# A change to a kernel

A Trainium2 kernel in Tile for eight cores. Each change is traced through the code before it is run; then its result is given, and at the end why.

## The inputs

From the reference program:

~~~python
kernel_name = 'mk_adaln_d1_jaxref_r8_dc369e'
~~~

The reference program's inputs, by name, type and shape, before any split over the cores:

~~~text
L0_attn_x: bfloat16 [16, 256, 128]
L0_attn_WQ_w: bfloat16 [128, 128]
L0_attn_WQ_b: bfloat16 [128]
L0_attn_WK_w: bfloat16 [128, 128]
L0_attn_WK_b: bfloat16 [128]
L0_attn_WV_w: bfloat16 [128, 128]
L0_attn_WV_b: bfloat16 [128]
L0_attn_Wo_w: bfloat16 [128, 128]
L0_attn_Wo_b: bfloat16 [128]
L0_ffn_router_w: bfloat16 [8, 128]
L0_ffn_w_fc: bfloat16 [8, 128, 512]
L0_ffn_b_fc: bfloat16 [8, 512]
L0_ffn_w_proj: bfloat16 [8, 512, 128]
L0_ffn_b_proj: bfloat16 [8, 128]
L0_c: bfloat16 [16, 128]
L0_wmod: bfloat16 [128, 768]
~~~

## The kernel

This version passes the check below. Lines that stand in the diff are not repeated here, as marked.

~~~python
import numpy as np
from concourse import mybir
F32 = mybir.dt.float32
BF = mybir.dt.bfloat16
U32 = mybir.dt.uint32
I32 = mybir.dt.int32
AF = mybir.ActivationFunctionType
ALU = mybir.AluOpType
CORES = ("core_a", "core_b", "hbm")
def input_shard_spec():
    return {"L0_attn_x": (CORES, None, None), "L0_c": (CORES, None)}
def _consts():
    import ml_dtypes
    rmt = np.zeros((128, 128), np.float32)
    for e in range(128):
        h, d = divmod(e, 8)
        if d < 4:
            rmt[e, h * 8 + d + 4] = 1.0
        else:
            rmt[e, h * 8 + d - 4] = -1.0
    freq = 1.0 / 10000.0 ** (2.0 * np.arange(4, dtype=np.float32) / 8)
    ang = np.arange(256, dtype=np.float32)[:, None] * freq[None, :].astype(np.float32)
    cos, sin = np.cos(ang), np.sin(ang)
    d = np.arange(128) % 4
    bfc = np.concatenate([np.eye(128, dtype=np.float32), rmt, cos.T[d], sin.T[d]], 1).astype(ml_dtypes.bfloat16)
    head_in_tile = (np.arange(128) % 32) // 8
    hm = (head_in_tile[:, None] == np.arange(4)[None, :]).astype(np.float32)
    iota8 = np.tile(np.arange(8, dtype=np.float32)[None, :], (128, 2))
    f = np.concatenate([hm, iota8], 1).astype(np.float32)
    return np.ascontiguousarray(bfc), np.ascontiguousarray(f)
def kernel(tc, ins, outs):
    nc = tc.nc
    cb_np, cf_np = _consts()
    cb_d = nc.inline_tensor(cb_np, name="constb")
    cf_d = nc.inline_tensor(cf_np, name="constf")
    SPLIT = (0, 1, 2)
    JOINT = (3, 4, 5, 6, 7)
# ... lines 38 to 46 stand in the diff
        nc.vector.memset(tiny[:], 0.0)
        tiny2 = cp.tile([128, 1], F32, name="tiny2")
        nc.scalar.activation(tiny2[:], tiny[:], AF.Exp)
        x = cp.tile([128, 2, 2, 128], BF, name="x")
        xv = ins["L0_attn_x"].rearrange("b (p i) c -> p b (i c)", i=2)
        xd = x[:].rearrange("p b i c -> p b (i c)")
        ct = cp.tile([2, 128], BF, name="ct")
        cbt = cp.tile([128, 768], BF, name="cbt")
        wmod = cp.tile([128, 768], BF, name="wmod")
        wqk = cp.tile([128, 2, 128], BF, name="wqk")
        bqk2 = cp.tile([2, 128], BF, name="bqk2")
        bvo2 = cp.tile([2, 128], BF, name="bvo2")
        cft = cp.tile([128, 20], F32, name="cft")
        wv = cp.tile([128, 128], BF, name="wv")
        wo = cp.tile([128, 128], BF, name="wo")
        rw = cp.tile([8, 128], BF, name="rw")
        bfr = cp.tile([32, 128], BF, name="bfr")
        bpj = cp.tile([8, 128], BF, name="bpj")
        wfc = cp.tile([128, 8, 512], BF, name="wfc")
        wpj = cp.tile([128, 8, 4, 128], BF, name="wpj")
# ... lines 67 to 81 stand in the diff
        for h in range(2):
            nc.sync.dma_start(out=wfc[:, 4 * h : 4 * h + 4, :], in_=ins["L0_ffn_w_fc"][4 * h : 4 * h + 4].rearrange("e c h -> c e h"))
            nc.sync.dma_start(
# ... lines 85 to 98 stand in the diff
        )
# ... lines 100 to 109 stand in the diff
            y = wp.tile([128, 2], F32, name="lny")
            v = wp.tile([128, 2], F32, name="lnv")
            t = wp.tile([128, 2], F32, name="lnt")
            for i in range(2):
                nc.vector.bn_stats(out=st[:, i, :], in_=src[:, i, :])
            yield
            for i in range(2):
                nc.vector.bn_aggr(out=mv[:, i, :], in_=st[:, i, :])
            nc.vector.tensor_scalar(out=v[:], in0=mv[:, :, 1], scalar1=1e-5, scalar2=None, op0=ALU.add)
            yield
            nc.vector.tensor_scalar(
                out=y[:].bitcast(I32), in0=v[:].bitcast(I32), scalar1=-0.5, scalar2=float(0x5F3759DF), op0=ALU.mult, op1=ALU.add
            )
            yield
            for _ in range(2):
                nc.vector.tensor_tensor(out=t[:], in0=y[:], in1=y[:], op=ALU.mult)
                yield
                nc.vector.scalar_tensor_tensor(out=t[:], in0=t[:], scalar=-0.5, in1=v[:], op0=ALU.mult, op1=ALU.mult)
                yield
                nc.vector.scalar_tensor_tensor(out=y[:], in0=t[:], scalar=1.5, in1=y[:], op0=ALU.add, op1=ALU.mult)
                yield
            for i in range(2):
                nc.vector.tensor_scalar(
                    out=z[:, i, :], in0=src[:, i, :], scalar1=mv[:, i, 0:1], scalar2=y[:, i : i + 1], op0=ALU.subtract, op1=ALU.mult
                )
        def run(g, n=None):
            k = 0
            for _ in g:
# ... lines 138 to 143 stand in the diff
        nc.scalar.activation(th[:], pt[:], AF.Tanh, scale=0.5)
        z0 = wp.tile([128, 2, 128], BF, name="z")
        z1 = wp.tile([128, 2, 128], BF, name="z")
# ... lines 147 to 207 stand in the diff
        nc.vector.scalar_tensor_tensor(out=t2[:], in0=pk[:, 1, :], scalar=bqk[:, 3:4], in1=sinT, op0=ALU.add, op1=ALU.mult)
        nc.gpsimd.tensor_tensor(out=kT[:, 0, :], in0=t1[:], in1=t2[:], op=ALU.add)
        q2 = wp.tile([128, 2, 256], BF, name="q2")
        for r in range(2):
            nc.scalar.activation(q2[:, r, :], pq[:, r, :], AF.Identity, bias=bqk[:, 2 * r : 2 * r + 1])
        t1 = wp.tile([128, 256], BF, name="t1")
        t2 = wp.tile([128, 256], BF, name="t2")
        t3 = wp.tile([128, 256], BF, name="t3")
# ... lines 216 to 231 stand in the diff
        rwT = cp.tile([128, 8], BF, name="rwT")
# ... lines 233 to 319 stand in the diff
            nc.vector.reciprocal(rc[:], o[:, :, :, 8])
            on = wp.tile([128, 2, 16, 8], BF, name="on")
            nc.vector.tensor_tensor(
                out=on[:], in0=o[:, :, :, 0:8], in1=rc[:].unsqueeze(3).broadcast_to([128, 2, 16, 8]), op=ALU.mult,
            )
            yield
            p = pm.tile([128, 2, 128], BF, name="pA", tag="A")
# ... lines 327 to 333 stand in the diff
                nc.tensor.matmul(py[:, i, :], lhsT=oT[:, i:256:2], rhs=woT[:, b, :], start=True, stop=True)
            x1b = x1[:, bs, :]
            nc.vector.tensor_tensor(out=x1b, in0=py[:], in1=xb[:, b], op=ALU.add)
            z = wp.tile([128, 2, 128], BF, name="z")
            ln = layernorm(x1b, z)
            run(ln, 3)
            yield
            run(ln, 3)
            yield
            run(ln, 3)
            yield
            run(ln)
            yield
            p = pm.tile([128, 2, 128], BF, name="pA", tag="A")
            for i in range(2):
                nc.tensor.transpose(p[:, i, :], z[:, i, :], ident)
            nc.vector.tensor_scalar(
                out=h2T[:, bs, :], in0=p[:], scalar1=mod1[:, 1, b : b + 1], scalar2=mod[:, 3, b : b + 1], op0=ALU.mult, op1=ALU.add
            )
            yield
            pl = pm.tile([128, 2, 8], F32, name="pA", tag="A")
            for i in range(2):
                nc.tensor.matmul(pl[:, i, :], lhsT=h2T[:, 2 * b + i, :], rhs=rwT[:], start=True, stop=True)
            m8 = wp.tile([128, 2, 8], F32, name="m8")
# ... lines 358 to 387 stand in the diff
                nc.tensor.transpose(pc[:, i, :], cbb[:, i, :], ident)
            cT8 = wp.tile([8, 2, 128], BF, name="cT8")
            nc.vector.tensor_copy(cT8[:], pc[:])
            yield
            pa = pm.tile([128, 2, 128], F32, name="pA", tag="A")
            for i in range(2):
                nc.tensor.matmul(pa[:, i, :], lhsT=cT8[:, i, :], rhs=bpj[:], start=True, stop=True)
            nc.vector.tensor_copy(acc[:, bs, :], pa[:])
# ... lines 396 to 414 stand in the diff
            nc.scalar.activation(pT[:], s[:, :, 0:384].rearrange("p j (g q) -> p j g q", q=128), AF.Exp, scale=SC)
            nc.gpsimd.affine_select(
                out=pT[:, :, 0:2, :], in_=pT[:, :, 0:2, :], pattern=[[0, 2], [0, 2], [1, 128]], base=0, channel_multiplier=-1,
                compare_op=ALU.is_ge, fill=0.0,
            )
            pts[n] = pT
        def pv_mm(n):
            b, i, jp = n // 8, (n % 8) // 2, n % 2
            if n % 8 == 0:
                os_[b] = po.tile([128, 2, 16, 9], F32, name="o", tag="O")
                nc.tensor.matmul(
                    os_[b][:].rearrange("p i h d -> p (i h d)"), lhsT=ones[:], rhs=zero[:], start=True, stop=False, skip_group_check=True
                )
            o, pT = os_[b], pts.pop(n)
            for jj in range(2):
                h = 4 * (2 * jp + jj) + i
                for qt, g, kt in ((1, 2, 0), (0, 0, 0), (1, 1, 1)):
                    nc.tensor.matmul(
                        o[:, qt, h, :], lhsT=pT[:, jj, g, :], rhs=vaug[:, 2 * b + kt, h, :], start=False, stop=(g == 1), skip_group_check=True
                    )
        def chain(*gs):
            for g in gs:
                yield from g
# ... lines 438 to 458 stand in the diff
            n = nt * 128
            rhs = h2T[:, t0 : t0 + nt, :].rearrange("c t p -> c (t p)")
            per = 1024 // n
            f = pb.tile([128, per, n], F32, name="f", tag="S")
            for k in range(per):
                kk = per * half + k
                nc.tensor.matmul(f[:, k, :], lhsT=wfc[:, e, 128 * kk : 128 * kk + 128], rhs=rhs, start=True, stop=True)
            return f
        def halves(u):
            return units[u][2] // 2
        gs_ = {}
        def gelu(u, half, f):
            e, t0, nt = units[u]
            n = nt * 128
            per = 1024 // n
            if half == 0:
                gs_[u] = wp.tile([128, 4, n], BF, name=f"g{nt}", bufs=2)
            for k in range(per):
                kk = per * half + k
                nc.scalar.activation(gs_[u][:, kk, :], f[:, k, :], AF.Gelu_apprx_tanh, bias=bfc[:, 4 * e + kk : 4 * e + kk + 1])
# ... lines 479 to 485 stand in the diff
            for i in range(nt):
                t = t0 + i
                nc.vector.scalar_tensor_tensor(
                    out=acc[:, t, :], in0=py[:, i, :], scalar=comb[:, t, e : e + 1], in1=acc[:, t, :], op0=ALU.mult, op1=ALU.add
                )
        pid = nc.sync.partition_id()
        ov = outs[0].rearrange("(r b) (p i) c -> b p r (i c)", r=8, i=2)
        def send(b):
            bs = slice(2 * b, 2 * b + 2)
            mine = cp.tile([128, 2, 128], BF, name=f"mine{b}")
            every = cp.tile([128, 8, 256], BF, name=f"every{b}")
            tmp = cp.tile([128, 2, 128], F32, name=f"tmp{b}")
            nc.vector.tensor_tensor(
                out=tmp[:], in0=acc[:, bs, :], in1=gbB[:, b, :].unsqueeze(1).broadcast_to([128, 2, 128]), op=ALU.mult
            )
            nc.vector.tensor_tensor(out=mine[:], in0=tmp[:], in1=x1[:, bs, :], op=ALU.add)
            with tc.collective(replica_groups=[list(range(8))], shared_outs=[every[:]], sems=1) as cc:
                (recv,) = cc.sems
                inc = cc.remote_dma_broadcast_einops(
                    every[:], mine[:].rearrange("p i c -> p (i c)"), remote_sem=recv, repeat="R p f -> S p R f"
                )
# ... lines 507 to 518 stand in the diff
            if k < 2:
                run(m1, 3 if k == 0 else 1)
            elif k == 2:
                run(m1)
            if k + 2 < len(flow):
                fs[k + 2] = fc(*flow[k + 2])
            if hf == 0 and u > 0:
                proj(u - 1)
                if u == len(SPLIT) + len(JOINT):
# ... lines 528 to 530 stand in the diff
~~~

## The check

Each version is built for the chip and then run in the instruction-level simulator with its race detector on. The run must end, and the outputs must be finite and agree with the reference within bounds. A version can fail by a data race, a semaphore race, a deadlock, NaN or inf, wrong values, a read of memory that it has not written, or a refusal by the build. The simulator fills memory that was never written with NaN and refuses most reads of bytes that still belong to an earlier tile. Tile gives a tile its slot at its first write; tiles of one tag take their slots in the order in which the code first writes them, while other ready work may be reordered; a deadlock over slots is found when the kernel is built.

## Change 1, to the kernel above

~~~diff
--- before.py
+++ after.py
@@ -38,9 +38,8 @@
     with (
         tc.sbuf_pool(name="c", bufs=1) as cp,
         tc.sbuf_pool(name="w", bufs=2) as wp,
-        tc.psum_pool(name="pm", bufs=2) as pm,
-        tc.psum_pool(name="pb", bufs=2) as pb,
-        tc.psum_pool(name="po", bufs=2) as po,
+        tc.psum_pool(name="pm", bufs=1) as pm,
+        tc.psum_pool(name="po", bufs=1) as po,
         tc.manual_schedule(),
     ):
         tiny = cp.tile([128, 1], F32, name="tiny")
@@ -67,15 +66,16 @@
         nc.gpsimd.dma_start(out=wmod[:], in_=ins["L0_wmod"][:, :])
         for i, n in enumerate(("Q", "K")):
             nc.gpsimd.dma_start(out=bqk2[i : i + 1, :], in_=ins[f"L0_attn_W{n}_b"][:].unsqueeze(0))
-        nc.sync.dma_start(out=xd[:, 0:1, :], in_=xv[:, 0:1, :])
+        nc.sync.dma_start(out=xd, in_=xv)
         nc.sync.dma_start(out=ct[:], in_=ins["L0_c"][:, :])
         nc.sync.dma_start(out=cbt[:], in_=cb_d[:])
         nc.sync.dma_start(out=wqk[:, 1, :], in_=ins["L0_attn_WK_w"][:, :])
         nc.sync.dma_start(out=wqk[:, 0, :], in_=ins["L0_attn_WQ_w"][:, :])
-        nc.sync.dma_start(out=xd[:, 1:2, :], in_=xv[:, 1:2, :])
         nc.sync.dma_start(out=cft[:], in_=cf_d[:])
         nc.sync.dma_start(out=wv[:], in_=ins["L0_attn_WV_w"][:, :])
         nc.sync.dma_start(out=wo[:], in_=ins["L0_attn_Wo_w"][:, :])
+        nc.gpsimd.dma_start(out=bvo2[0:1, :], in_=ins["L0_attn_WV_b"][:].unsqueeze(0))
+        nc.gpsimd.dma_start(out=bvo2[1:2, :], in_=ins["L0_attn_Wo_b"][:].unsqueeze(0))
         nc.sync.dma_start(out=rw[:], in_=ins["L0_ffn_router_w"][:, :])
         nc.sync.dma_start(out=bfr[:], in_=ins["L0_ffn_b_fc"].rearrange("e (k p) -> (e k) p", p=128))
         nc.sync.dma_start(out=bpj[:], in_=ins["L0_ffn_b_proj"][:, :])
@@ -85,14 +85,13 @@
                 out=wpj[:, 4 * h : 4 * h + 4, :, :],
                 in_=ins["L0_ffn_w_proj"][4 * h : 4 * h + 4].rearrange("e (k p) c -> p e k c", p=128),
             )
-        ident_late = cbt[:, 0:128]
         rmt = cbt[:, 128:256]
         cosT = cbt[:, 256:512]
         sinT = cbt[:, 512:768]
         hm = cft[:, 0:4]
         iota8 = cft[:, 4:12]
         ones = cp.tile([128, 128], BF, name="ones")
-        nc.gpsimd.memset(ones[:], 1.0)
+        nc.vector.memset(ones[:], 1.0)
         idt = cp.tile([128, 128], BF, name="idt")
         nc.gpsimd.affine_select(
             out=idt[:], in_=ones[:], pattern=[[1, 128]], base=0, channel_multiplier=-1, compare_op=ALU.is_equal, fill=0.0
@@ -100,10 +99,8 @@
         ident = idt[:]
         zero = cp.tile([128, 288], BF, name="zero")
         vaug = cp.tile([128, 4, 16, 9], BF, name="vaug")
-        nc.gpsimd.memset(zero[:], 0.0)
-        nc.gpsimd.memset(vaug[:], 1.0)
-        for i, n in enumerate(("V", "o")):
-            nc.gpsimd.dma_start(out=bvo2[i : i + 1, :], in_=ins[f"L0_attn_W{n}_b"][:].unsqueeze(0))
+        nc.vector.memset(zero[:], 0.0)
+        nc.vector.memset(vaug[:], 1.0)
         def layernorm(src, z):
             st = wp.tile([128, 2, 6], F32, name="st")
             mv = wp.tile([128, 2, 2], F32, name="mv")
@@ -138,6 +135,8 @@
                 k += 1
                 if k == n:
                     return
+        pp_ctx = tc.psum_pool(name="pp", bufs=1)
+        pp = pp_ctx.__enter__()
         pt = pm.tile([128, 2], BF, name="pA", tag="A")
         nc.tensor.transpose(pt[:], ct[:], ident[0:2, 0:2])
         th = cp.tile([128, 2], F32, name="th")
@@ -147,61 +146,62 @@
         ln0 = layernorm(x[:, 0], z0)
         ln1 = layernorm(x[:, 1], z1)
         run(ln0, 3)
-        sil = cp.tile([128, 2], F32, name="sil")
+        sil = cp.tile([128, 3, 2], F32, name="sil")
         sp = cp.tile([128, 3, 2], BF, name="sp")
-        nc.vector.scalar_tensor_tensor(out=sil[:], in0=th[:], scalar=1.0, in1=pt[:], op0=ALU.add, op1=ALU.mult)
-        run(ln0, 1)
-        nc.vector.tensor_copy(sp[:, 0, :], sil[:])
-        run(ln0, 1)
-        nc.vector.tensor_tensor(out=sil[:], in0=sil[:], in1=sp[:, 0, :], op=ALU.subtract)
-        run(ln0, 1)
-        nc.vector.tensor_copy(sp[:, 1, :], sil[:])
-        run(ln0, 1)
-        nc.vector.tensor_tensor(out=sp[:, 2, :], in0=sil[:], in1=sp[:, 1, :], op=ALU.subtract)
+        nc.vector.scalar_tensor_tensor(out=sil[:, 0, :], in0=th[:], scalar=1.0, in1=pt[:], op0=ALU.add, op1=ALU.mult)
+        nc.gpsimd.tensor_copy(sp[:, 0, :], sil[:, 0, :])
+        nc.gpsimd.tensor_tensor(out=sil[:, 1, :], in0=sil[:, 0, :], in1=sp[:, 0, :], op=ALU.subtract)
+        nc.gpsimd.tensor_copy(sp[:, 1, :], sil[:, 1, :])
+        nc.gpsimd.tensor_tensor(out=sp[:, 2, :], in0=sil[:, 1, :], in1=sp[:, 1, :], op=ALU.subtract)
         run(ln0)
         mod = cp.tile([128, 6, 2], F32, name="mod")
         mod1 = cp.tile([128, 2, 2], F32, name="mod1")
-        pqk = pm.tile([128, 2, 256], F32, name="pA", tag="A")
+        pqk = pp.tile([128, 2, 256], F32, name="pqk")
         wqkT = cp.tile([128, 2, 256], BF, name="wqkT")
-        for w in (1, 0):
-            nc.tensor.matmul(pqk[:, w, :], lhsT=wqk[:, w, :], rhs=cbt[:, 0:256], start=True, stop=True)
-        for w in (1, 0):
-            nc.scalar.copy(wqkT[:, w, :], pqk[:, w, :])
-        def modmm(js):
-            p = pm.tile([128, len(js), 2], F32, name="pA", tag="A")
-            for n, j in enumerate(js):
-                for t in range(3):
-                    nc.tensor.matmul(p[:, n, :], lhsT=wmod[:, j * 128 : (j + 1) * 128], rhs=sp[:, t, :], start=(t == 0), stop=(t == 2))
-            return p
-        pmod = modmm((0, 1))
-        nc.vector.tensor_scalar(out=mod[:, 0:2, :], in0=pmod[:], scalar1=0.5, scalar2=None, op0=ALU.mult)
-        nc.vector.tensor_scalar(out=mod1[:, 0, :], in0=mod[:, 1, :], scalar1=1.0, scalar2=None, op0=ALU.add)
+        pmod = pp.tile([128, 6, 2], F32, name="pmod")
         bcol = cp.tile([128, 4], BF, name="bcol")
         bqk = cp.tile([128, 4], F32, name="bqk")
         hT = cp.tile([128, 2, 256], BF, name="hT")
         qm = cp.tile([128, 2, 4, 256], BF, name="qm")
         kT = cp.tile([128, 2, 256], BF, name="kT")
         wvT = cp.tile([128, 128], BF, name="wvT")
-        pz = pm.tile([128, 2, 128], BF, name="pA", tag="A")
+        def modmm(js):
+            for j in js:
+                for t in range(3):
+                    nc.tensor.matmul(pmod[:, j, :], lhsT=wmod[:, j * 128 : (j + 1) * 128], rhs=sp[:, t, :], start=(t == 0), stop=(t == 2))
+        for w in (1, 0):
+            nc.tensor.matmul(pqk[:, w, :], lhsT=wqk[:, w, :], rhs=cbt[:, 0:256], start=True, stop=True)
+        modmm((1, 0))
+        for w in (1, 0):
+            nc.scalar.copy(wqkT[:, w, :], pqk[:, w, :])
+        nc.scalar.activation(mod[:, 0:2, :], pmod[:, 0:2, :], AF.Copy, scale=0.5)
+        nc.vector.tensor_scalar(out=mod1[:, 0, :], in0=pmod[:, 1, :], scalar1=0.5, scalar2=1.0, op0=ALU.mult, op1=ALU.add)
+        pz = pp.tile([128, 2, 128], BF, name="pz")
+        pbr = pp.tile([128, 8], F32, name="pbr")
+        pbc = pm.tile([128, 2], BF, name="pA", tag="A")
+        nc.tensor.transpose(pbc[:], bqk2[:], ident[0:2, 0:2])
+        nc.scalar.copy(bcol[:, 0:2], pbc[:])
         for i in range(2):
             nc.tensor.transpose(pz[:, i, :], z0[:, i, :], ident)
-        hv = hT[:, 0, :].rearrange("c (p i) -> c i p", i=2)
-        nc.scalar.activation(hv[:, 0, :], pz[:, 0, :], AF.Identity, scale=mod1[:, 0, 0:1], bias=mod[:, 0, 0:1])
-        nc.vector.tensor_scalar(out=hv[:, 1, :], in0=pz[:, 1, :], scalar1=mod1[:, 0, 0:1], scalar2=mod[:, 0, 0:1], op0=ALU.mult, op1=ALU.add)
-        pbc = pm.tile([128, 4], BF, name="pA", tag="A")
-        nc.tensor.transpose(pbc[:, 0:2], bqk2[:], ident[0:2, 0:2])
-        nc.scalar.copy(bcol[:, 0:2], pbc[:, 0:2])
-        pk = pm.tile([128, 2, 256], F32, name="pA", tag="A")
-        for r in range(2):
-            nc.tensor.matmul(pk[:, r, :], lhsT=wqkT[:, 1, 128 * r : 128 * r + 128], rhs=hT[:, 0, :], start=True, stop=True)
-        pbr = po.tile([128, 4], F32, name="pO", tag="O")
         nc.tensor.matmul(pbr[:, 0:2], lhsT=ident, rhs=bcol[:, 0:2], start=True, stop=True)
         nc.tensor.matmul(pbr[:, 2:4], lhsT=rmt, rhs=bcol[:, 0:2], start=True, stop=True)
-        nc.scalar.copy(bqk[:], pbr[:])
-        pq = pm.tile([128, 2, 256], F32, name="pA", tag="A")
+        modmm((2, 5, 3, 4))
+        zv = pz[:].rearrange("c i p -> c p i")
+        hv = hT[:, 0, :].rearrange("c (p i) -> c p i", i=2)
+        nc.scalar.activation(hv[:, 64:128, :], zv[:, 64:128, :], AF.Identity, scale=mod1[:, 0, 0:1], bias=mod[:, 0, 0:1])
+        nc.vector.tensor_scalar(
+            out=hv[:, 0:64, :], in0=zv[:, 0:64, :], scalar1=mod1[:, 0, 0:1], scalar2=mod[:, 0, 0:1], op0=ALU.mult, op1=ALU.add
+        )
+        nc.scalar.copy(bqk[:], pbr[:, 0:4])
+        run(ln1, 6)
+        def nat(b):
+            return hT[:, b, :]
+        pk = pp.tile([128, 2, 256], F32, name="pk")
+        pq = pp.tile([128, 2, 256], F32, name="pq")
         for r in range(2):
-            nc.tensor.matmul(pq[:, r, :], lhsT=wqkT[:, 0, 128 * r : 128 * r + 128], rhs=hT[:, 0, :], start=True, stop=True)
-        run(ln1, 2)
+            nc.tensor.matmul(pk[:, r, :], lhsT=wqkT[:, 1, 128 * r : 128 * r + 128], rhs=nat(0), start=True, stop=True)
+        for r in range(2):
+            nc.tensor.matmul(pq[:, r, :], lhsT=wqkT[:, 0, 128 * r : 128 * r + 128], rhs=nat(0), start=True, stop=True)
         t1 = wp.tile([128, 256], BF, name="t1")
         t2 = wp.tile([128, 256], BF, name="t2")
         nc.vector.scalar_tensor_tensor(out=t1[:], in0=pk[:, 0, :], scalar=bqk[:, 1:2], in1=cosT, op0=ALU.add, op1=ALU.mult)
@@ -216,16 +216,39 @@
         nc.vector.tensor_tensor(out=t1[:], in0=q2[:, 0, :], in1=cosT, op=ALU.mult)
         nc.vector.tensor_tensor(out=t2[:], in0=q2[:, 1, :], in1=sinT, op=ALU.mult)
         nc.vector.tensor_tensor(out=t3[:], in0=t1[:], in1=t2[:], op=ALU.add)
-        for i in range(4):
-            nc.vector.tensor_scalar(out=qm[:, 0, i, :], in0=t3[:], scalar1=hm[:, i : i + 1], scalar2=None, op0=ALU.mult)
+        def qmask(b, t, i):
+            nc.vector.tensor_scalar(out=qm[:, b, i, :], in0=t[:], scalar1=hm[:, i : i + 1], scalar2=None, op0=ALU.mult)
+        qmask(0, t3, 0)
+        qmask(0, t3, 1)
         pwv = pm.tile([128, 128], BF, name="pA", tag="A")
         nc.tensor.transpose(pwv[:], wv[:], ident)
         nc.scalar.copy(wvT[:], pwv[:])
-        pv = pm.tile([128, 2, 128], F32, name="pA", tag="A")
+        nc.scalar.activation(mod[:, 2:6, :], pmod[:, 2:6, :], AF.Copy, scale=0.5)
+        pbo = pm.tile([128, 42], BF, name="pA", tag="A")
+        nc.tensor.transpose(pbo[:, 0:2], bvo2[:], ident[0:2, 0:2])
+        nc.scalar.copy(bcol[:, 2:4], pbo[:, 0:2])
+        gsg = cp.tile([128, 2, 2], F32, name="gsg")
+        gv = cp.tile([128, 3, 2], F32, name="gv")
+        graw = mod[:].rearrange("p (a b) t -> p a b t", b=3)[:, :, 2, :]
+        nc.gpsimd.tensor_scalar(out=gsg[:], in0=graw, scalar1=0.0, scalar2=2.0, op0=ALU.is_ge, op1=ALU.mult)
+        nc.gpsimd.tensor_scalar(out=gsg[:], in0=gsg[:], scalar1=-1.0, scalar2=None, op0=ALU.add)
+        nc.gpsimd.tensor_tensor(out=gv[:, 0:2, :], in0=graw, in1=gsg[:], op=ALU.mult)
+        nc.gpsimd.tensor_scalar(out=gv[:, 0:2, :], in0=gv[:, 0:2, :], scalar1=0.25, scalar2=None, op0=ALU.max)
+        nc.gpsimd.tensor_tensor(out=gv[:, 0:2, :], in0=gv[:, 0:2, :], in1=gsg[:], op=ALU.mult)
+        nc.gpsimd.tensor_tensor(out=gv[:, 2, :], in0=gv[:, 0, :], in1=bcol[:, 3:4].broadcast_to([128, 2]), op=ALU.mult)
+        dg = cp.tile([128, 6, 128], BF, name="dg")
+        nc.gpsimd.affine_select(
+            out=dg[:], in_=gv[:].rearrange("p a b -> p (a b)").unsqueeze(2).broadcast_to([128, 6, 128]), pattern=[[0, 6], [1, 128]],
+            base=0, channel_multiplier=-1, compare_op=ALU.is_equal, fill=0.0,
+        )
+        pv = pp.tile([128, 2, 128], F32, name="pv")
         for i in range(2):
             nc.tensor.matmul(pv[:, i, :], lhsT=hT[:, 0, 128 * i : 128 * i + 128], rhs=wvT[:], start=True, stop=True)
         nc.scalar.copy(vaug[:, 0:2, :, 0:8], pv[:].rearrange("p i (h d) -> p i h d", d=8))
-        gab = cp.tile([128, 2, 2], F32, name="gab")
+        run(ln1)
+        pp_ctx.__exit__(None, None, None)
+        pb_ctx = tc.psum_pool(name="pb", bufs=3)
+        pb = pb_ctx.__enter__()
         woT = cp.tile([128, 2, 128], BF, name="woT")
         xb = cp.tile([128, 2, 2, 128], F32, name="xb")
         gbB = cp.tile([128, 2, 128], F32, name="gbB")
@@ -233,87 +256,62 @@
         bfc = cp.tile([128, 32], F32, name="bfc")
         def pre1():
             b = 1
-            run(ln1)
             p = pm.tile([128, 2, 128], BF, name="pA", tag="A")
-            yield
             for i in range(2):
                 nc.tensor.transpose(p[:, i, :], z1[:, i, :], ident)
-            nc.vector.tensor_scalar(
-                out=hT[:, b, :].rearrange("c (p i) -> c i p", i=2), in0=p[:], scalar1=mod1[:, 0, b : b + 1], scalar2=mod[:, 0, b : b + 1],
-                op0=ALU.mult, op1=ALU.add,
-            )
-            yield
-            ps = {}
+            nc.vector.tensor_scalar(out=hT[:, b, :].rearrange("c (p i) -> c i p", i=2), in0=p[:], scalar1=mod1[:, 0, b : b + 1], scalar2=mod[:, 0, b : b + 1], op0=ALU.mult, op1=ALU.add)
+            qmask(0, t3, 2)
+            yield
             for w in (1, 0):
-                ps[w] = pm.tile([128, 2, 256], F32, name="pA", tag="A")
+                ps = pm.tile([128, 2, 256], F32, name="pA", tag="A")
                 for r in range(2):
-                    nc.tensor.matmul(ps[w][:, r, :], lhsT=wqkT[:, w, 128 * r : 128 * r + 128], rhs=hT[:, b, :], start=True, stop=True)
+                    nc.tensor.matmul(ps[:, r, :], lhsT=wqkT[:, w, 128 * r : 128 * r + 128], rhs=nat(b), start=True, stop=True)
                 t1 = wp.tile([128, 256], BF, name="t1")
                 t2 = wp.tile([128, 256], BF, name="t2")
-                nc.vector.scalar_tensor_tensor(out=t1[:], in0=ps[w][:, 0, :], scalar=bqk[:, w : w + 1], in1=cosT, op0=ALU.add, op1=ALU.mult)
+                nc.vector.scalar_tensor_tensor(out=t1[:], in0=ps[:, 0, :], scalar=bqk[:, w : w + 1], in1=cosT, op0=ALU.add, op1=ALU.mult)
                 nc.vector.scalar_tensor_tensor(
-                    out=t2[:], in0=ps[w][:, 1, :], scalar=bqk[:, 2 + w : 3 + w], in1=sinT, op0=ALU.add, op1=ALU.mult
+                    out=t2[:], in0=ps[:, 1, :], scalar=bqk[:, 2 + w : 3 + w], in1=sinT, op0=ALU.add, op1=ALU.mult
                 )
                 if w == 1:
                     nc.vector.tensor_tensor(out=kT[:, b, :], in0=t1[:], in1=t2[:], op=ALU.add)
+                    qmask(0, t3, 3)
                     yield
                 else:
-                    t3 = wp.tile([128, 256], BF, name="t3")
-                    nc.vector.tensor_tensor(out=t3[:], in0=t1[:], in1=t2[:], op=ALU.add)
-                    for i in range(4):
-                        nc.vector.tensor_scalar(out=qm[:, b, i, :], in0=t3[:], scalar1=hm[:, i : i + 1], scalar2=None, op0=ALU.mult)
-                        if i == 0:
-                            yield
+                    t4 = wp.tile([128, 256], BF, name="t4")
+                    nc.vector.tensor_tensor(out=t4[:], in0=t1[:], in1=t2[:], op=ALU.add)
+                    qmask(1, t4, 0)
+                    yield
             pv = pm.tile([128, 2, 128], F32, name="pA", tag="A")
             for i in range(2):
                 nc.tensor.matmul(pv[:, i, :], lhsT=hT[:, b, 128 * i : 128 * i + 128], rhs=wvT[:], start=True, stop=True)
             nc.vector.tensor_copy(vaug[:, 2:4, :, 0:8], pv[:].rearrange("p i (h d) -> p i h d", d=8))
+            for i in range(1, 4):
+                qmask(1, t4, i)
         def prep2():
-            p = modmm((2, 3, 4, 5))
-            nc.vector.tensor_scalar(out=mod[:, 2:6, :], in0=p[:], scalar1=0.5, scalar2=None, op0=ALU.mult)
+            p = pm.tile([128, 2, 128], F32, name="pA", tag="A")
+            nc.tensor.matmul(p[:], lhsT=wo[:], rhs=dg[:, 0:2, :], start=True, stop=True)
+            nc.vector.tensor_copy(woT[:], p[:])
             nc.vector.tensor_scalar(out=mod1[:, 1, :], in0=mod[:, 4, :], scalar1=1.0, scalar2=None, op0=ALU.add)
-            gsg = cp.tile([128, 2, 2], F32, name="gsg")
-            graw = mod[:].rearrange("p (a b) t -> p a b t", b=3)[:, :, 2, :]
-            nc.vector.tensor_scalar(out=gsg[:], in0=graw, scalar1=0.0, scalar2=2.0, op0=ALU.is_ge, op1=ALU.mult)
-            nc.vector.tensor_scalar(out=gsg[:], in0=gsg[:], scalar1=-1.0, scalar2=None, op0=ALU.add)
-            nc.vector.tensor_tensor(out=gab[:], in0=graw, in1=gsg[:], op=ALU.mult)
-            nc.vector.scalar_tensor_tensor(out=gab[:], in0=gab[:], scalar=0.25, in1=gsg[:], op0=ALU.max, op1=ALU.mult)
-            p = pm.tile([128, 42], BF, name="pA", tag="A")
+            yield
+            pg = pm.tile([128, 4, 128], F32, name="pA", tag="A")
+            nc.tensor.matmul(pg[:], lhsT=ones[:], rhs=dg[:, 2:6, :], start=True, stop=True)
+            nc.vector.tensor_copy(gbB[:], pg[:, 0:2, :])
+            for b in range(2):
+                nc.vector.tensor_tensor(
+                    out=xb[:, b], in0=pg[:, 2 + b, :].unsqueeze(1).broadcast_to([128, 2, 128]), in1=x[:, b], op=ALU.add
+                )
+            yield
+            p = pm.tile([128, 40], BF, name="pA", tag="A")
             nc.tensor.transpose(p[:, 0:8], rw[:], ident[0:8, 0:8])
             nc.tensor.transpose(p[:, 8:40], bfr[:], ident[0:32, 0:32])
-            nc.tensor.transpose(p[:, 40:42], bvo2[:], ident[0:2, 0:2])
             nc.vector.tensor_copy(rwT[:], p[:, 0:8])
             nc.vector.tensor_copy(bfc[:], p[:, 8:40])
-            nc.vector.tensor_copy(bcol[:, 2:4], p[:, 40:42])
-            yield
-            for b in range(2):
-                wog = wp.tile([128, 128], BF, name="wog")
-                dg = wp.tile([128, 2, 128], BF, name="dg")
-                ac = wp.tile([128, 1], F32, name="ac")
-                nc.vector.tensor_scalar(out=wog[:], in0=wo[:], scalar1=gab[:, 0, b : b + 1], scalar2=None, op0=ALU.mult)
-                p = pm.tile([128, 128], BF, name="pA", tag="A")
-                nc.tensor.transpose(p[:], wog[:], ident)
-                nc.vector.tensor_copy(woT[:, b, :], p[:])
-                nc.vector.tensor_scalar(out=dg[:, 1, :], in0=ident, scalar1=gab[:, 1, b : b + 1], scalar2=None, op0=ALU.mult)
-                yield
-                pr = pm.tile([128, 1], F32, name="pA", tag="A")
-                nc.tensor.matmul(pr[:], lhsT=woT[:, b, :], rhs=bcol[:, 2:3], start=True, stop=True)
-                nc.vector.scalar_tensor_tensor(
-                    out=ac[:], in0=bcol[:, 3:4], scalar=gab[:, 0, b : b + 1], in1=pr[:], op0=ALU.mult, op1=ALU.add
-                )
-                nc.vector.tensor_scalar(out=dg[:, 0, :], in0=ident, scalar1=ac[:], scalar2=None, op0=ALU.mult)
-                yield
-                pg = pm.tile([128, 2, 128], F32, name="pA", tag="A")
-                nc.tensor.matmul(pg[:], lhsT=ones[:], rhs=dg[:], start=True, stop=True)
-                nc.vector.tensor_tensor(
-                    out=xb[:, b], in0=pg[:, 0, :].unsqueeze(1).broadcast_to([128, 2, 128]), in1=x[:, b], op=ALU.add
-                )
-                nc.vector.tensor_copy(gbB[:, b, :], pg[:, 1, :])
-                yield
         x1 = cp.tile([128, 4, 128], F32, name="x1")
         h2T = cp.tile([128, 4, 128], BF, name="h2T")
         comb = cp.tile([128, 4, 8], F32, name="comb")
         acc = cp.tile([128, 4, 128], F32, name="acc")
+        bvf = cp.tile([128, 1], F32, name="bvf")
+        nc.gpsimd.tensor_copy(bvf[:], bcol[:, 2:3])
         def mid(b, o):
             bs = slice(2 * b, 2 * b + 2)
             rc = wp.tile([128, 2, 16], F32, name="rc")
@@ -327,7 +325,9 @@
             for i in range(2):
                 nc.tensor.transpose(p[:, i, :], on[:, i].rearrange("p h d -> p (h d)"), ident)
             oT = wp.tile([128, 256], BF, name="oT")
-            nc.vector.tensor_copy(oT[:].rearrange("p (i q) -> p i q", i=2), p[:])
+            nc.vector.tensor_scalar(
+                out=oT[:].rearrange("p (i q) -> p i q", i=2), in0=p[:], scalar1=bvf[:], scalar2=None, op0=ALU.add
+            )
             yield
             py = pm.tile([128, 2, 128], F32, name="pA", tag="A")
             for i in range(2):
@@ -358,30 +358,29 @@
             ix = wp.tile([128, 2, 8], U32, name="ix")
             ixf = wp.tile([128, 2, 8], F32, name="ixf")
             gg = wp.tile([128, 2, 2], F32, name="gg")
-            df = wp.tile([128, 2], F32, name="df")
+            df = wp.tile([128, 2, 2], F32, name="df")
             lg = wp.tile([128, 2, 8], F32, name="lg")
             nc.vector.tensor_copy(lg[:], pl[:])
             for i in range(2):
                 nc.vector.max(m8[:, i, :], lg[:, i, :])
-            nc.vector.tensor_tensor(out=df[:], in0=m8[:, :, 0], in1=m8[:, :, 1], op=ALU.subtract)
-            tg = wp.tile([128, 2], F32, name="tg")
+            nc.vector.tensor_tensor(out=df[:, :, 0], in0=m8[:, :, 0], in1=m8[:, :, 1], op=ALU.subtract)
+            nc.vector.tensor_tensor(out=df[:, :, 1], in0=m8[:, :, 1], in1=m8[:, :, 0], op=ALU.subtract)
+            tg = wp.tile([128, 2, 2], F32, name="tg")
             nc.scalar.activation(tg[:], df[:], AF.Tanh, scale=0.5)
             for i in range(2):
                 nc.vector.max_index(ix[:, i, :], m8[:, i, :], lg[:, i, :])
             nc.vector.tensor_copy(ixf[:], ix[:])
             yield
-            nc.vector.tensor_scalar(out=gg[:, :, 0], in0=tg[:], scalar1=0.5, scalar2=0.5, op0=ALU.mult, op1=ALU.add)
-            nc.vector.tensor_scalar(out=gg[:, :, 1], in0=tg[:], scalar1=-0.5, scalar2=0.5, op0=ALU.mult, op1=ALU.add)
+            nc.vector.tensor_scalar(out=gg[:], in0=tg[:], scalar1=0.5, scalar2=0.5, op0=ALU.mult, op1=ALU.add)
             c2 = wp.tile([128, 2, 2, 8], F32, name="c2")
-            for i in range(2):
-                for k in range(2):
-                    nc.vector.tensor_scalar(
-                        out=c2[:, k, i, :], in0=iota8, scalar1=ixf[:, i, k : k + 1], scalar2=gg[:, i, k : k + 1],
-                        op0=ALU.is_equal, op1=ALU.mult,
-                    )
-            nc.vector.tensor_tensor(out=comb[:, bs, :], in0=c2[:, 0], in1=c2[:, 1], op=ALU.add)
+            nc.vector.tensor_tensor(
+                out=c2[:], in0=iota8.unsqueeze(1).unsqueeze(1).broadcast_to([128, 2, 2, 8]),
+                in1=ixf[:, :, 0:2].unsqueeze(3).broadcast_to([128, 2, 2, 8]), op=ALU.is_equal,
+            )
+            nc.vector.tensor_tensor(out=c2[:], in0=c2[:], in1=gg[:].unsqueeze(3).broadcast_to([128, 2, 2, 8]), op=ALU.mult)
+            nc.vector.tensor_tensor(out=comb[:, bs, :], in0=c2[:, :, 0, :], in1=c2[:, :, 1, :], op=ALU.add)
             cbb = wp.tile([128, 2, 8], BF, name="cbb")
-            nc.vector.tensor_copy(cbb[:], comb[:, bs, :])
+            nc.gpsimd.tensor_copy(cbb[:], comb[:, bs, :])
             yield
             pc = pm.tile([8, 2, 128], BF, name="pA", tag="A")
             for i in range(2):
@@ -396,19 +395,18 @@
         SC = 1.0 / np.sqrt(8.0).item()
         os_ = {}
         pts = {}
-        def scores(n):
-            b, i, jp = n // 8, (n % 8) // 2, n % 2
-            s = pb.tile([128, 2, 512], F32, name="s", tag="S")
-            for g in range(2):
-                for jj in range(2):
-                    rows = slice(64 * jp + 32 * jj, 64 * jp + 32 * jj + 32)
-                    if g == 0:
-                        nc.tensor.matmul(
-                            s[:, jj, 0:384].rearrange("p (g q) -> p g q", q=128)[:, 0:3:2, :], lhsT=kT[rows, b, 0:128],
-                            rhs=qm[rows, b, i, :].rearrange("p (g q) -> p g q", q=128), start=True, stop=False,
-                        )
-                    else:
-                        nc.tensor.matmul(s[:, jj, 128:256], lhsT=kT[rows, b, 128:256], rhs=qm[rows, b, i, 128:256], start=False, stop=True)
+        def scores(g):
+            b, i = g // 4, g % 4
+            s = [pb.tile([128, 2, 512], F32, name="s", tag="S") for _ in range(2)]
+            for j in range(4):
+                rows = slice(32 * j, 32 * j + 32)
+                nc.tensor.matmul(
+                    s[j // 2][:, j % 2, 0:384].rearrange("p (g q) -> p g q", q=128)[:, 0:3:2, :], lhsT=kT[rows, b, 0:128],
+                    rhs=qm[rows, b, i, :].rearrange("p (g q) -> p g q", q=128), start=True, stop=False,
+                )
+            for j in range(4):
+                rows = slice(32 * j, 32 * j + 32)
+                nc.tensor.matmul(s[j // 2][:, j % 2, 128:256], lhsT=kT[rows, b, 128:256], rhs=qm[rows, b, i, 128:256], start=False, stop=True)
             return s
         def softmax(n, s):
             pT = wp.tile([128, 2, 3, 128], BF, name="pT", bufs=4)
@@ -438,21 +436,30 @@
                 yield
         def step(g):
             next(g, None)
-        ss = {0: scores(0), 1: scores(1)}
         early = chain(pre1(), prep2())
-        m0 = m1 = None
-        for n in range(16):
-            softmax(n, ss.pop(n))
-            if n >= 1:
-                pv_mm(n - 1)
-            if n + 2 < 16:
-                ss[n + 2] = scores(n + 2)
-            if n == 9:
+        m0 = None
+        s_next = scores(0)
+        step(early)
+        for g in range(8):
+            s_cur = s_next
+            softmax(2 * g, s_cur[0])
+            softmax(2 * g + 1, s_cur[1])
+            if g + 1 < 8:
+                s_next = scores(g + 1)
+            if g:
+                pv_mm(2 * g - 1)
+            if g == 4:
                 run(early)
                 m0 = mid(0, os_[0])
-            step(m0 if m0 is not None else early)
-        pv_mm(15)
-        m1 = mid(1, os_[1])
+            if g >= 4:
+                step(m0)
+            pv_mm(2 * g)
+            step(early if m0 is None else m0)
+        pb_ctx.__exit__(None, None, None)
+        pf_ctx = tc.psum_pool(name="pf", bufs=2)
+        pb = pf_ctx.__enter__()
+        py_ctx = tc.psum_pool(name="py", bufs=2)
+        pyp = py_ctx.__enter__()
         units = [(e, 0, 2) for e in SPLIT] + [(e, 0, 4) for e in JOINT] + [(e, 2, 2) for e in SPLIT]
         def fc(u, half):
             e, t0, nt = units[u]
@@ -479,7 +486,7 @@
         def proj(u):
             e, t0, nt = units[u]
             g = gs_.pop(u)
-            py = po.tile([128, nt, 128], F32, name="y", tag="O")
+            py = pyp.tile([128, nt, 128], F32, name="y", tag="Y")
             for i in range(nt):
                 for k in range(4):
                     nc.tensor.matmul(py[:, i, :], lhsT=g[:, k, 128 * i : 128 * i + 128], rhs=wpj[:, e, k, :], start=(k == 0), stop=(k == 3))
@@ -507,12 +514,13 @@
                 cc.wait_inc(recv, inc, acquire=[every[:]])
             with tc.If(pid == 0):
                 nc.sync.dma_start(out=ov[b], in_=every[:])
-        run(m0)
         flow = [(u, hf) for u in range(len(units)) for hf in range(halves(u))]
         fs = {}
         for k in range(2):
-            if units[flow[k][0]][1:] == (0, 2):
-                fs[k] = fc(*flow[k])
+            fs[k] = fc(*flow[k])
+        pv_mm(15)
+        run(m0)
+        m1 = mid(1, os_[1])
         run(m1, 3)
         for k, (u, hf) in enumerate(flow):
             gelu(u, hf, fs.pop(k))
@@ -528,3 +536,5 @@
                     send(0)
         proj(len(units) - 1)
         send(1)
+        py_ctx.__exit__(None, None, None)
+        pf_ctx.__exit__(None, None, None)
~~~

### Trace

1. The diff, in order.
- Pools: `pm` and `po` drop to one buffer. `pb` leaves the `with`. Later come `pp` (bufs=1), `pb` (bufs=3), `pf` and `py` (bufs=2 each).
- DMAs: `x` is loaded in one piece, and the `bvo2` loads move earlier.
- Constants: `ident_late` goes; the memsets of `ones`, `zero` and `vaug` move to VectorE.
- Prologue: `sil` is [128,3,2] and split on GpSimd; `pmod` is one six-column tile; `hT` is cut by token range.
- Gates: `gsg`, `gv` and `dg` are built on GpSimd, and `bvf` is new.
- `pre1` and `prep2` are rewritten around `qmask`, `t4`, `dg` and single `pA` tiles.
- `mid`: `oT` adds `bvf`; the router uses wider tiles.
- `scores(g)` makes two tiles; the main loop has eight trips.
- The tail moves `fc` before `pv_mm(15)` and `run(m0)`.

2. PSUM banks, 2 KiB per partition each, eight in all. `pp` has seven names: `pqk` 2048 B, `pmod` 48 B, `pz` 512 B, `pbr` 32 B, `pk` 2048 B, `pq` 2048 B, `pv` 1024 B. That is seven banks. `pm` tag A takes one, which gives eight. `po` is open but has no tile here, since the old `pO` became `pbr`; its first tile is `os_[0]`, after `pp_ctx.__exit__`. Slots are given at first write, so the sum is 8 of 8. If an empty open pool already held a bank, the sum would be 9; no printed line charges one. Some risk stays.

3. Attention phase: `s` is 4096 B, two banks; three buffers give 6, plus `pm` 1 and `po` 1 (1152 B), so 8. Expert phase: `f` is two banks twice, `y` (at most 2048 B) one bank twice, plus 2, so 8. Pools close last-in first-out: `pp`, then `pb`, then `py` before `pf`. Each is left after its readers were issued: `q2` reads `pq`, `vaug` reads `pv`, `softmax(15)` reads `s`.

4. Does one `pA` slot deadlock? Here it is enough that each tile sees its last read issued before the next tile's first write. `pt` is read by `th` and `sil`, then `pbc` by the `bcol` copy, then `pwv`, then `pbo`. In `pre1` each `ps` is read by both VectorE instructions before its `yield`. In `prep2`, `p`, `pg`, `p` are each read before the next. In `mid`, `py` is read by `out=x1b`, `pl` by the `lg` copy, `pc` by `cT8`, `pa` by `acc`, none across a yield. `early` ends by `run(early)` before `m0` begins, and `run(m0)` before `m1`. No two holders overlap.

5. Does one `po` slot deadlock? At g=4, `pv_mm(2*g-1)` is `pv_mm(7)`, the last write of `os_[0]`. Then `m0 = mid(0, os_[0])` and `step(m0)` run to the first yield, issuing both reads, `rc` and `on`. Only then does `pv_mm(8)` write `os_[1]`. The slot can be freed in time.

6. The `s` tag: scores(0) takes slots 0 and 1. At g=0 both softmaxes are issued, then scores(1) takes slot 2 and a freed slot. At g=7 nothing is allocated. `pT` has at most three live (2g-1, 2g, 2g+1) of four. Heads: n=2g gives `i=(n%8)//2`=g%4 and jp=0, matching `s[0]` with j=0,1; n=2g+1 matches `s[1]` with j=2,3.

7. Four row tiles now issue back to back. The Trainium skill's PSUM page warns that different row tiles must not write one bank at once. Each `s[j // 2][:, j % 2]` spans 512 fp32, a whole bank, so the four targets are four banks. The second matmul in a bank uses the same rows. Its `start=False` finds columns 128:256 cleared by the first and overwrites them, as wanted.

8. `qm` and `kT` order. scores(0) needs qm(0,0) and scores(1) needs qm(0,1); both precede the loop. The `step` before the loop writes qm(0,2); the g=0 step writes kT(1) and qm(0,3); g=1 writes qm(1,0); g=2 writes `vaug` for batch 1 and qm(1,1..3); g=3 writes `woT`; `run(early)` at g=4 writes `gbB` and `xb`. scores(2) comes at g=1, scores(3) at g=2, scores(4) at g=3, scores(5) at g=4. All follow their writers. `t3` in `pre1` is the outer tile, since the local one is now `t4`, and tag `t3` has no later tile.

9. `pmod`: each j runs t=0,1,2 before the next j starts. A later start clears bits over the bank but not data, as the Trainium skill's PSUM page says, so finished columns survive. ACT and VectorE reads against PE writes in this bank are within one tensor, where Tile serialises different engines. The same covers `zv[:, 64:128, :]` on ACT and `zv[:, 0:64, :]` on VectorE. Column 2p+i of `hT` is kept by `"c (p i) -> c p i"`, and the halves cover all 128 p.

10. `sil` split: sp0 = bf(s), sil1 = s-sp0, sp1 = bf(sil1), sp2 = sil1-sp1; same values. GpSimd touches only SBUF here, on equal partitions. `gv`, `gsg`, `mod` and `bcol` are SBUF too.

11. Gates: `graw` picks j=2 and 5, already in `mod[:, 2:6, :]`. `gv` repeats multiply by sign, max 0.25, multiply by sign; its row 2 is gate times `bcol[:, 3:4]`, filled by the `pbo` copy. `dg` keeps n==p, so it is six diagonals. `wo` as lhsT against `dg[:, 0:2, :]` gives wo[n,m]*gate[n], the old transposed `wog`. `ones` against `dg[:, 2:6, :]` is 512 columns, one bank: 0:2 is `gbB`, 2+b is gate*bo. The dropped `pr` term returns as `scalar1=bvf[:]` on `oT`, whose partitions are channels; projecting o+bv equals the old sum. The new bf16 rounding of the gate is small. The `affine_select` takes fp32 in and bf16 out; the Trainium skill does not say this is barred.

12. Router: df1 = -df0, and 0.5*tanh(x/2)+0.5 gives both weights. `c2` is [i,k,e], and `comb` sums k=0 and k=1; shapes are [128,2,2,8] throughout.

13. `ln1`: nine yields. `run(ln1, 6)` then `run(ln1)` finish before `pre1` reads `z1`.

14. Tail: `fc(0,0)` now precedes `run(m0)`. Is `h2T[:, 0:2]` written? `m0` is stepped twice in each of g=4..7, eight times. The yields follow `on`, `oT`, three partial norms, the final norm, then `h2T` at the seventh. It is written. `fc` for JOINT is issued at k=1: `m1` has had 3+3+1=7 steps, so `h2T[:, 2:4]` exists. `proj(0)` at k=1 follows `run(m0)`, so `acc` and `comb` exist. `fc(k+2)` follows `gelu(k)`, so two `f` slots suffice. `pv_mm(15)` needs `pts[15]` and `os_[1]`, and precedes `m1`.

15. `ident_late` has no printed user. SBUF growth is a few KiB at most.

16. No certain fault was found. The riskiest access is `fc` reading `h2T` before `run(m0)`; the seventh step, at g=7, closes it. The remaining doubt is the exact eight banks of `pp` and `pm` beside the still empty `po`, and the mixed-dtype `affine_select`. A pass is the forecast.

Verdict before the run: it passes the check (chance of passing: 77 in 100).

### Result

The version was refused by the build.

~~~text
ValueError: Not enough space for pool "pp" with 14 kb per partition, max_allocated=0 in MemoryType.PSUM. There was 6 banks left
Pool allocated at kernel.py:153
~~~

## Trying a fix

Step 2 named the case that came true: the still empty `po` holds its bank. `pm` and `po` leave the message's "6 banks", while `pp` asks "14 kb", seven banks. Moving `pbr` to `po`'s idle tag O brings `pp` to six; `os_[0]` is first written after `bqk` has read it.

~~~diff
--- before.py
+++ after.py
@@ -178,5 +178,5 @@
         nc.vector.tensor_scalar(out=mod1[:, 0, :], in0=pmod[:, 1, :], scalar1=0.5, scalar2=1.0, op0=ALU.mult, op1=ALU.add)
         pz = pp.tile([128, 2, 128], BF, name="pz")
-        pbr = pp.tile([128, 8], F32, name="pbr")
+        pbr = po.tile([128, 8], F32, name="pO", tag="O")
         pbc = pm.tile([128, 2], BF, name="pA", tag="A")
         nc.tensor.transpose(pbc[:], bqk2[:], ident[0:2, 0:2])
~~~

The prologue now holds `pm` 1, `po` 1 and `pp` 6, exactly eight banks. The one new slot dependence is short: both `pbr` matmuls and the ScalarE copy into `bqk` are issued long before `pv_mm(0)` writes `os_[0]`, so no deadlock over tag O follows. The later phases also total eight. The refusal came before most of the change was built, so a fault in the mixed-dtype `affine_select` or the GpSimd gates may still show. Chance of passing: 82 in 100.

The patched version passed the check.

The run confirms that six banks for `pp` fit; it was not run on a chip. The patch cures the fault for the check and gives up only the move of `pbr` out of `po`: `os_[0]` now waits for `bqk`'s read. "The refusal came before most of the change was built" is unsupported: the refused size includes `pv`, written after the mixed-dtype `affine_select`. No other printed phase exceeds eight banks.

## Why change 1 failed

A pool's space counts while the pool is open, not from its tiles' first writes. The refusal bears this out, since `po` had no tile before `pp_ctx.__exit__`. The Trainium skill's PSUM page gives the eight banks. Before the change no pool was opened inside another phase: `pm` 2, `pb` 4 and `po` 2 filled the eight banks throughout, and `pbr` was a tile of `po`.

On a chip. The build refuses this version, so no program exists and nothing reaches a chip.

The trace in hindsight. Step 2 went wrong. It counted seven banks for `pp` and one for `pm` correctly, then left `po` out because "Slots are given at first write". That rule concerns which slot a tile gets inside a pool; it does not say that an open pool without a written tile takes no space. The ground "no printed line charges one" is the absence of a rule, not a rule.

The printed code showed the tightness: `tc.psum_pool(name="po", bufs=1) as po` is opened in the `with`, and `pp_ctx.__enter__()` runs inside it. Step 3 itself counted `po` as one bank in the next two phases. Step 2 stated the nine-bank case and step 16 kept it as a doubt, so the place was reached but ranked wrongly.

Step 16's other doubt, the mixed-dtype `affine_select`, stands unchanged in the patched version and was accepted there.

To carry over. When a change splits PSUM into pools with separate lifetimes, add up the banks of every pool still open at each entry, for each name or tag `bufs` times the banks of its largest tile, and count an outer pool even if its first tile is written later.
